# A change to a kernel

A Trainium2 kernel in raw Bass. Each change is traced through the code before it is run; then its result is given, and at the end why.

## The inputs

From the reference program:

~~~python
kernel_name = 'mk_seq_postln_d2_jaxref_r8_36e66a'
~~~

The reference program's inputs, by name, type and shape:

~~~text
L0_attn_x: float32 [4, 512, 512]
L0_attn_Wqkv: float32 [512, 384]
L0_attn_bqkv: float32 [384]
L0_attn_Wo: float32 [128, 512]
L0_attn_bo: float32 [512]
L0_ffn_gate_w: float32 [2048, 512]
L0_ffn_gate_scale: float32 [2048, 1]
L0_ffn_up_w: float32 [2048, 512]
L0_ffn_up_scale: float32 [2048, 1]
L0_ffn_down_w: float32 [512, 2048]
L0_ffn_down_scale: float32 [512, 1]
L1_attn_Wqkv: float32 [512, 384]
L1_attn_bqkv: float32 [384]
L1_attn_Wo: float32 [128, 512]
L1_attn_bo: float32 [512]
L1_ffn_w1: float32 [1376, 512]
L1_ffn_w2: float32 [1376, 512]
L1_ffn_w3: float32 [512, 1376]
~~~

## The kernel

This version passes the check below. Parts that the changes do not touch are left out, as marked.

~~~python
from contextlib import ExitStack
import numpy as np
import concourse.bass as bass
from concourse import mybir
F32 = mybir.dt.float32
F16 = mybir.dt.float16
BF16 = mybir.dt.bfloat16
F8 = mybir.dt.float8e4
I32 = mybir.dt.int32
ALU = mybir.AluOpType
ACT = mybir.ActivationFunctionType
AX = mybir.AxisListType
RMAX = bass.bass_isa.ReduceOp.max
P = 128
B, SEQ, H = 4, 512, 512
D = H // 4
KT = H // P
TT = SEQ // P
F0 = 2048
NT0 = F0 // P
F1 = 1376
NT1 = -(-F1 // P)
LASTROWS = F1 - (NT1 - 1) * P
# ... lines 24 to 26 left out
STRIPE = NT1 * P
SBLK = STRIPE // BLK
NSTR = 2 * KT * NT1 * P // STRIPE
# ... lines 30 to 37 left out
                -0.28444138169288635, -0.18477343022823334, -0.09105003625154495, 0.0,
                0.07958029955625534, 0.16093020141124725, 0.24611230194568634,
                0.33791524171829224, 0.44070982933044434, 0.5626170039176941,
                0.7229568362236023, 1.0], np.float32)
BOUNDS = (NF4[:-1] + NF4[1:]) * np.float32(0.5)
# ... lines 43 to 53 stand in the diff
def build(nc, io):
    ctx = ExitStack()
    with ctx:
        def sb(name, shape, dt=F32):
            return ctx.enter_context(nc.sbuf_tensor(name, shape, dt))
# ... lines 59 to 63 left out
        x_nat = sb("x_nat", [P, B * TT * H])
        xh = sb("xh", [P, KT, B * SEQ], F16)
        xl = sb("xl", [P, KT, B * SEQ], F16)
# ... lines 67 to 69 left out
        sring = sb("sring", [P, 2, SEQ])
        wqkv = sb("wqkv", [P, 1536])
        wo = sb("wo", [P, H])
        bo_bc = sb("bo_bc", [P, H])
        sc_bc = sb("sc_bc", [P, H])
# ... lines 75 to 80 left out
        g_sc = sb("g_sc", [P, NT0])
        u_sc = sb("u_sc", [P, NT0])
        g1_sc = sb("g1_sc", [P, NT1])
        u1_sc = sb("u1_sc", [P, NT1])
# ... lines 85 to 94 left out
        NAM = 2 * KT * NT1 * 2 + 2 * PBLK
# ... lines 96 to 103 left out
        tg = view(reg_t, 0, 4096, F16).rearrange("p (k f) -> p k f", k=KT)
        tu = view(reg_t, 4096, 4096, F16).rearrange("p (k f) -> p k f", k=KT)
        td = view(reg_t, 8192, 2048, F8).rearrange("p (k f) -> p k f", k=NT0)
        xs = view(reg_t, 10240, 2048)
        below = [view(reg_t, 10240 + 1024 * i, 1024, BF16) for i in range(2)]
        w3h = view(reg_t, 0, 2816, F16).rearrange("p (k f) -> p k f", k=NT1)
        w3l = view(reg_t, 2816, 2816, F16).rearrange("p (k f) -> p k f", k=NT1)
        hh1 = view(reg_t, 5632, 2816, F16).rearrange("p (k f) -> p k f", k=NT1)
        hl1 = view(reg_t, 8448, 2816, F16).rearrange("p (k f) -> p k f", k=NT1)
        w12h = view(reg_a, 0, 5632, F16).rearrange("p (s f) -> p s f", f=P)
        w12l = view(reg_a, 5632, 5632, F16).rearrange("p (s f) -> p s f", f=P)
# ... lines 115 to 141 left out
        bank = [ctx.enter_context(nc.psum_tensor(f"bank{i}", [P, 512], F32)) for i in range(8)]
# ... lines 143 to 145 left out
        g_ps, u_ps = bank[0:2], bank[2:4]
# ... lines 147 to 162 left out
        v_tern = sem("v_tern")
# ... lines 164 to 173 left out
        class AttnSems:
            def __init__(self, tag):
# ... lines 176 to 183 left out
                self.q_sb = sem(tag + "_q_sb")
                self.k_sb = sem(tag + "_k_sb")
                self.v_sb = sem(tag + "_v_sb")
# ... lines 187 to 192 left out
                self.y_rd = sem(tag + "_y_rd")
                self.ln = sem(tag + "_ln")
                self.xhi = sem(tag + "_xhi")
                self.xlo = sem(tag + "_xlo")
        class FfnSems:
            def __init__(self, tag):
                self.g_mm = sem(tag + "_g_mm")
                self.u_mm = sem(tag + "_u_mm")
# ... lines 201 to 203 left out
                self.silu = sem(tag + "_silu")
# ... lines 205 to 207 left out
                self.y_rd = sem(tag + "_y_rd")
                self.ln = sem(tag + "_ln")
# ... lines 210 to 212 left out
                self.xlo = sem(tag + "_xlo")
        class QuantSems:
            def __init__(self, tag):
# ... lines 216 to 222 left out
                self.tq_a = sem(tag + "_tq_a")
                self.tq_d = sem(tag + "_tq_d")
        at = [AttnSems(f"a{l}") for l in range(2)]
        ff = [FfnSems(f"f{l}") for l in range(2)]
        nf = QuantSems("nf")
# ... lines 228 to 249 left out
        def _(sp):
            sp.dma_start(wqkv[:, :].rearrange("p (k f) -> p k f", k=KT), io["wqkv"][0]).then_inc(s_w0, 16)
# ... lines 252 to 275 left out
            sp.wait_ge(at[0].y_mm, B * TT)
            sp.dma_start(wo[:, :], io["wo"][1]).then_inc(s_w1, 16)
            sp.wait_ge(at[0].xb, B * TT)
# ... lines 279 to 283 left out
            def copy_x(b):
                sp.wait_ge(ff[0].ln, b + 1)
                o = b * (TT * H)
                dst = x_nat[:, o:o + TT * H] if isinstance(b, int) else x_nat[:, bass.ds(o, TT * H)]
                sp.dma_start(dst, xs).then_inc(ff[0].xcp, 16)
# ... lines 289 to 291 left out
            sp.wait_ge(nf.rel, NB)
            load_stripe(1)
            with sp.Fori(1, B) as b:
                sp.wait_ge(nf.rel, b * (2 * NB))
                load_stripe(b * 2)
                copy_x(b - 1)
                sp.wait_ge(nf.rel, b * (2 * NB) + NB)
# ... lines 299 to 302 left out
            sp.wait_ge(nf.rel, NSTR * NB)
            load_w3(2, am3[0], s_am3[0])
            sp.wait_ge(nf.dq, NSTR)
# ... lines 306 to 310 left out
            for c in range(1, len(w3_part)):
                if c == 1:
                    sp.wait_ge(at[1].v_mm, B)
# ... lines 314 to 316 left out
            with sp.Fori(0, B) as b:
                sp.wait_ge(ff[1].ln, b + 1)
                sp.dma_start(io["out"][bass.ds(b, 1), :, :, :].rearrange("a p t f -> p (a t) f"),
                             x_nat[:, bass.ds(b * (TT * H), TT * H)].rearrange("p (t f) -> p t f", t=TT)
# ... lines 321 to 323 left out
        def _(pool):
# ... lines 325 to 333 left out
            def add_bo(l, b):
                a = at[l]
                for t in range(TT):
                    v = x_nat[:, (b * TT + t) * H:(b * TT + t + 1) * H]
# ... lines 338 to 344 left out
            def lo0(n, j):
                f = ff[0]
# ... lines 347 to 349 left out
            def norm_stripe(s):
                pool.wait_ge(s_nraw, 16 * (s + 1))
                v = nraw.rearrange("p (b c) -> p b c", c=BLK)
                r = rc[:, bass.ds(s * SBLK, SBLK)].unsqueeze(2).to_broadcast([P, SBLK, BLK])
                pool.tensor_tensor(v, v, r, ALU.mult).then_inc(nf.xn, 1)
            def add_x(b):
                f = ff[0]
                pool.wait_ge(f.y_rd, 4 * b + 4)
                for t in range(TT):
                    off = (b * TT + t) * H
                    xn = x_nat[:, bass.ds(off, H)] if not isinstance(b, int) else x_nat[:, off:off + H]
                    tile = xs[:, t * H:(t + 1) * H]
                    m = pool.tensor_tensor(tile, tile, xn, ALU.add)
                m.then_inc(f.xb, 1)
# ... lines 364 to 370 stand in the diff
                    if j == SPLIT:
                        norm_stripe(2 * b + 1)
                    if j == 1 and not first:
                        add_x(b - 1)
# ... lines 375 to 391 left out
            for b in range(B):
                pool.wait_ge(ff[0].xcp, 16 * (b + 1))
                pool.wait_ge(ff[0].xlo, 4 * (b + 1))
# ... lines 395 to 399 left out
            def body1(b, first):
                f = ff[1]
                for j in range(NT1):
                    n = b * NT1 + j
                    pool.wait_ge(f.hi, n + 1)
# ... lines 405 to 413 stand in the diff
                body1(b, False)
        @block.scalar
        def _(act):
            def load_xT(b):
# ... lines 418 to 426 left out
            def compare(m, c):
# ... lines 428 to 431 left out
                wait(act, v_tern, i - 1)
# ... lines 433 to 435 left out
            def q_evac(l, b):
                a, u = at[l], bufs[l]
                act.wait_ge(a.q_mm, b + 1)
                sc = SCALE if l == 0 else fac[:, 7:8]
                act.activation(u["qT"], q_ps[:, :], ACT.Identity, bias=bqs[:, l:l + 1], scale=sc).then_inc(a.q_sb, 1)
            def x_hi(a, kt, src, b):
                act.activation(xh[:, kt, bass.ds(b * SEQ, SEQ)] if not isinstance(b, int) else
                               xh[:, kt, b * SEQ:(b + 1) * SEQ], src[:, :], ACT.Copy, scale=XSCALE).then_inc(a.xhi, 1)
            def attention(l):
                a, u = at[l], bufs[l]
# ... lines 446 to 450 left out
                for b in range(B):
# ... lines 452 to 464 left out
                    if l == 1 and b == 0:
                        act.wait_ge(ff[0].xcp, 16 * B)
# ... lines 467 to 478 left out
                    elif l == 1:
                        last_x_hi(ff[0])
# ... lines 481 to 487 left out
            def last_x_hi(a):
                for kt in range(KT):
                    act.wait_ge(a.xt_mm, 4 * (B - 1) + kt + 1)
                    x_hi(a, kt, roll[kt], B - 1)
# ... lines 492 to 504 left out
            def w3_hi(c):
                t, half, b0, nb = w3_part[c]
                w = nb * BLK
                act.wait_ge(n3.dq, c + 1)
                if half == 0:
                    wait(act, n3.tq_mm, 8 * t)
                act.activation(n3h[:, half * STRIPE:half * STRIPE + w], nacc[:, 0:w], ACT.Copy).then_inc(n3.hi, 1)
            def w3_tq_hi(i):
                t, r, s0, ns = tq3_groups[i]
                act.wait_ge(n3.tq_mm, 2 * i + 1)
                act.activation(w3h[:, s0:s0 + ns, (2 * t + r) * P:(2 * t + r + 1) * P],
                               tq3_bank(i, 0)[:, :].bitcast(F16)[:, 0:ns * P].rearrange(
                                   "p (s f) -> p s f", f=P), ACT.Copy).then_inc(n3.tq_a, 1)
            def ffn0():
                f = ff[0]
                def tq_hi(s, j):
                    e = (j + 1) % 2
                    for i, (pb, s0, ns) in enumerate(((g_ps[e], 0, 8), (g_ps[1 - e], 8, 3))):
                        act.wait_ge(f.tq_mm, 4 * s + (1, 3)[i])
                        act.activation(w12h[:, bass.ds(s * NT1 + s0, ns), :],
                                       pb[:, :].bitcast(F16)[:, 0:ns * P].rearrange("p (s f) -> p s f", f=P),
                                       ACT.Copy).then_inc(nf.tq_a, 1)
                def body(b, first):
                    for j in range(NT0):
                        n = b * NT0 + j
                        half = int(j >= SPLIT)
                        s = 2 * b + half
                        act.wait_ge(f.g_mm, n + 1)
# ... lines 533 to 538 stand in the diff
                                act.wait_ge(nf.xn, s + 1)
                            m = s * NB + k
                            if not (first and half == 0 and k < 2):
                                act.wait_ge(nf.stt, m - 1)
                            act.activation(nrel[(k + half) % 2], nraw, ACT.Relu, scale=BIG,
                                           bias=-BIG * float(BOUNDS[k])).then_inc(nf.rel, 1)
# ... lines 545 to 552 stand in the diff
                            wait(act, f.tq_mm, 4 * sd if not (first and j == SPLIT) else 0)
                            act.activation(nhi, nacc, ACT.Copy).then_inc(nf.hi, 1)
                        if j == 2 and not first:
                            tq_hi(2 * b - 1, j)
                        if j == SPLIT + 2:
                            tq_hi(2 * b, j)
                        if j == 6 and not first:
                            for kt, pb in enumerate((g_ps[1], u_ps[1], g_ps[0], u_ps[0])):
# ... lines 561 to 565 left out
                act.wait_ge(nf.dq, NSTR)
                act.wait_ge(f.tq_mm, 4 * (NSTR - 1))
                act.activation(nhi, nacc, ACT.Copy).then_inc(nf.hi, 1)
                tq_hi(NSTR - 1, NT0 - 1)
            def ffn1():
                f = ff[1]
                def body(b, first):
                    for j in range(NT1):
                        n = b * NT1 + j
                        act.wait_ge(f.g_mm, n + 1)
                        if not first or j >= 2:
# ... lines 577 to 596 stand in the diff
                        relus_w3(3, 0, NB)
                        w3_hi(3)
                        for i in range(4, 8):
                            w3_tq_hi(i)
                body(0, True)
# ... lines 602 to 608 left out
        def _(pe):
            def operands(l, b):
                if l == 0:
                    return [(wqkv[:, :].rearrange("p (k f) -> p k f", k=KT), xT, 0)]
                wh = wq_h.rearrange("p (k f) -> p k f", k=KT)
                wl = wq_l.rearrange("p (k f) -> p k f", k=KT)
                return [(wh, xh, b * SEQ), (wh, xl, b * SEQ), (wl, xh, b * SEQ)]
            def project_qk(l, b):
                a = at[l]
                if l == 0:
                    pe.wait_ge(s_xT, 16 * (b + 1))
                else:
                    pe.wait_ge(ff[0].xlo, 4 * (b + 1))
                passes = operands(l, b)
                np_ = KT * len(passes)
                for part, (ps, mm, used) in enumerate(((q_ps, a.q_mm, a.q_sb), (k_ps, a.k_mm, a.k_sb))):
                    wait(pe, used, b)
                    i = 0
                    for kt in range(KT):
                        for w, x, c0 in passes:
                            m = pe.matmul(ps[:, :], w[:, kt, part * D:(part + 1) * D], x[:, kt, c0:c0 + SEQ],
                                          start=(i == 0), stop=(i == np_ - 1))
                            i += 1
                    m.then_inc(mm, 1)
            def project_v(l, b):
                a = at[l]
                passes = operands(l, b)
                np_ = KT * len(passes)
                wait(pe, a.v_sb, b)
                for t in range(TT):
                    i = 0
                    for kt in range(KT):
                        for w, x, c0 in passes:
                            m = pe.matmul(v_ps[:, t * D:(t + 1) * D], x[:, kt, c0 + t * P:c0 + (t + 1) * P],
# ... lines 643 to 645 left out
            def transpose_x(src, done, banks, kts):
                for kt in kts:
                    for t in range(TT):
                        m = pe.transpose(banks[kt][:, t * P:(t + 1) * P], src[:, t * H + kt * P:t * H + (kt + 1) * P],
                                         idf[:, :])
                    m.then_inc(done, 1)
            def attention(l):
                a, u = at[l], bufs[l]
                project_qk(l, 0)
                project_v(l, 0)
                for b in range(B):
                    pe.wait_ge(a.q_sb, b + 1)
                    pe.wait_ge(a.k_sb, b + 1)
                    if l == 1 and b == 0:
                        pe.wait_ge(ff[0].y_rd, 4 * B)
                    for t in range(TT):
                        wait(pe, a.y_rd, 4 * (b - 1) + t + 1)
                        pe.matmul(roll[t][:, :], u["qT"][:, t * P:(t + 1) * P], u["kT"], start=True,
# ... lines 664 to 669 stand in the diff
                        pe.matmul(misc_ps[:, 0:3], ones[:, :], asum3[:, :], start=True, stop=True).then_inc(t_misc, 1)
                    if l == 1 and b == 1:
                        pe.wait_ge(v_diag, 1)
                        pe.wait_ge(a.o_sb, b)
                        for t in range(2):
# ... lines 675 to 677 left out
                    pe.wait_ge(a.exp, 4 * b + 4)
                    for kt in range(KT):
                        for t in range(TT):
                            m = pe.transpose(roll[kt][:, t * P:(t + 1) * P], u["pr"][:, t, kt * P:(kt + 1) * P],
                                             idf[:, :])
# ... lines 683 to 688 stand in the diff
                    if l == 1 and b == 1:
                        pe.wait_ge(v_sc1, 1)
                    for kt in range(KT):
                        pe.wait_ge((a.pt_a, a.pt_d)[kt % 2], 2 * b + kt // 2 + 1)
                        m = pe.matmul(o_ps[:, :], u["v"][:, kt * D:(kt + 1) * D], u["pT"][:, kt, :],
                                      start=(kt == 0), stop=(kt == KT - 1))
                    m.then_inc(a.o_mm, 1)
                    if b >= 1:
                        pe.wait_ge(a.ln, b)
                        transpose_x(x_nat[:, (b - 1) * TT * H:b * TT * H], a.xt_mm, roll, range(KT))
                    elif l == 1:
                        pe.wait_ge(ff[0].xcp, 16 * B)
                        transpose_x(x_nat[:, (B - 1) * TT * H:B * TT * H], ff[0].xt_mm, roll, range(KT))
                    pe.wait_ge(a.o_sb, b + 1)
                    for t in range(TT):
                        if l == 1 and b == 0:
                            pe.wait_ge(ff[0].xlo, 4 * (B - 1) + t + 1)
# ... lines 706 to 711 stand in the diff
                transpose_x(x_nat[:, (B - 1) * TT * H:B * TT * H], a.xt_mm, roll, range(KT))
            def ffn0():
                f = ff[0]
                def down(n, j):
                    pe.wait_ge(f.lo, n + 1)
                    pe.ldweights(hring[:, j % 4, 0:P], tile_position=(0, 0))
                    pe.wait_ge(v_tern, 12)
                    for part, ring in enumerate((hring, lring)):
                        for t in range(TT):
                            m = pe.matmul(y_ps[t][:, :], ring[:, j % 4, t * P:(t + 1) * P], td[:, j, :],
                                          start=(j == 0 and part == 0), stop=(j == NT0 - 1 and part == 1))
                    m.then_inc(f.d_mm, 1)
                def tq(s, j, n, full):
                    e = (j + 1) % 2
                    pe.wait_ge(nf.lo, s + 1)
                    for i, (pb, src, s0, ns, used, d) in enumerate(
                            ((g_ps[e], nhi, 0, 8, f.silu, 0), (u_ps[e], nlo, 0, 8, f.h, 0),
                             (g_ps[1 - e], nhi, 8, 3, f.silu, 1), (u_ps[1 - e], nlo, 8, 3, f.h, 1))):
                        pe.wait_ge(used, n + d)
                        for k in range(ns):
                            m = pe.transpose(pb[:, :].bitcast(F16)[:, k * P:(k + 1) * P],
# ... lines 733 to 770 stand in the diff
                        if j == SPLIT + 2:
                            tq(2 * b, j, n, True)
                        if j == 6 and not first:
                            pe.wait_ge(f.ln, b)
                            for kt, (pb, used, d) in enumerate(((g_ps[1], f.silu, 0), (u_ps[1], f.h, 0),
                                                                (g_ps[0], f.silu, 1), (u_ps[0], f.h, 1))):
                                pe.wait_ge(used, n + d)
# ... lines 778 to 780 left out
                    body(b, False)
                for j in (NT0 - 2, NT0 - 1):
                    down((B - 1) * NT0 + j, j)
                tq(NSTR - 1, NT0 - 1, B * NT0 - 1, True)
# ... lines 785 to 813 stand in the diff
                            if half:
                                pe.wait_ge(f.silu, NT1)
                                pe.wait_ge(f.h, NT1)
                                transpose_w3(range(4, 8))
                            for used in (n3.tq_a, n3.tq_d):
                                pe.wait_ge(used, 4 * (half + 1))
                            down(b, half * 2 * P, 2 * P, half)
                    else:
                        pe.wait_ge(f.y_rd, 4 * b)
                        down(b, 0, H, 1)
                def down(b, c0, w, last):
                    for j in range(NT1):
                        rows = P if j < NT1 - 1 else LASTROWS
                        pe.wait_ge(f.lo, b * NT1 + j + 1)
                        for part, (hp, wp) in enumerate(((hh1, w3h), (hh1, w3l), (hl1, w3h))):
                            for t in range(TT):
                                m = pe.matmul(y_ps[t][:, c0:c0 + w], hp[0:rows, j, t * P:(t + 1) * P],
                                              wp[0:rows, j, c0:c0 + w],
                                              start=(j == 0 and part == 0), stop=(j == NT1 - 1 and part == 2))
                        if last:
                            m.then_inc(f.d_mm, 1)
                def transpose_w3(groups):
                    for i in groups:
                        t, r, s0, ns = tq3_groups[i]
                        if i % 4 == 0:
                            pe.wait_ge(n3.lo, 2 * t + 2)
                        for part, (src, used) in enumerate(((n3h, n3.tq_a), (n3l, n3.tq_d))):
                            wait(pe, used, i - 1)
                            for k in range(ns):
                                c = r * F1 + (s0 + k) * P
                                m = pe.transpose(tq3_bank(i, part)[:, :].bitcast(F16)[:, k * P:(k + 1) * P],
# ... lines 845 to 853 left out
            pe.wait_ge(nf.tq_a, 2 * NSTR)
            pe.wait_ge(nf.tq_d, 2 * NSTR)
# ... lines 856 to 859 left out
        def _(dve):
# ... lines 861 to 871 left out
            def tern(m, c):
# ... lines 873 to 876 left out
                STT(out=tern_dst(m, c), in0=raw2[n % 2], scalar=thr[:, m, 0:1], in1=below[i % 2], op0=ALU.is_ge,
                    op1=ALU.subtract, **tern_mode(m)).then_inc(v_tern, 1)
# ... lines 879 to 920 left out
            def layernorm(src, dst, done):
                ln_stats(src)
                ln_rsqrt()
                ln_apply(src, dst, done)
            def x_lo(a, kt, src, b):
                c = slice(b * SEQ, (b + 1) * SEQ) if isinstance(b, int) else bass.ds(b * SEQ, SEQ)
                STT(out=xl[:, kt, c], in0=src[:, :], scalar=XSCALE, in1=xh[:, kt, c], op0=ALU.mult,
                    op1=ALU.subtract).then_inc(a.xlo, 1)
            def attention(l):
                a, u = at[l], bufs[l]
                def k_evac(b):
                    dve.wait_ge(a.k_mm, b + 1)
                    if l == 0:
                        TS(u["kT"], k_ps[:, :], bcol[:, 0, 1:2], None, ALU.add).then_inc(a.k_sb, 1)
                    else:
                        TS(u["kT"], k_ps[:, :], fac[:, 6:7], bcol[:, 1, 1:2], ALU.mult, ALU.add).then_inc(a.k_sb, 1)
                def v_evac(b):
# ... lines 938 to 942 left out
                    if l == 0:
                        TTo(out, src, bias, ALU.add).then_inc(a.v_sb, 1)
                    else:
                        STT(out=out, in0=src, scalar=fac[:, 6:7], in1=bias, op0=ALU.mult,
                            op1=ALU.add).then_inc(a.v_sb, 1)
                def tile(b):
                    return lambda t: x_nat[:, (b * TT + t) * H:(b * TT + t + 1) * H]
                k_evac(0)
                v_evac(0)
                for b in range(B):
# ... lines 953 to 957 left out
                    if b >= 1:
                        layernorm(tile(b - 1), tile(b - 1), a.ln)
                    elif l == 1:
                        xs_tile = lambda t: xs[:, t * H:(t + 1) * H]
                        dve.wait_ge(ff[0].xb, B)
                        layernorm(xs_tile, xs_tile, ff[0].ln)
# ... lines 964 to 975 left out
                    if l == 1 and b == 0:
                        dve.wait_ge(ff[0].xcp, 16 * B)
# ... lines 978 to 985 left out
                    if b >= 1:
                        for kt in range(KT):
                            dve.wait_ge(a.xhi, 4 * (b - 1) + kt + 1)
                            x_lo(a, kt, roll[kt], b - 1)
                    elif l == 1:
                        last_x_lo(ff[0])
# ... lines 992 to 1000 left out
                    for t in range(TT):
                        dve.wait_ge(a.y_mm, 4 * b + t + 1)
                        dve.wait_ge(a.xb, 4 * b + t + 1)
                        STT(out=tile(b)(t), in0=roll[t][:, :], scalar=rinv[:, t:t + 1], in1=tile(b)(t), op0=ALU.mult,
                            op1=ALU.add).then_inc(a.y_rd, 1)
                    if l == 0 and b in (1, 2):
                        tern(b - 1, 2)
                        tern(b - 1, 3)
# ... lines 1009 to 1015 stand in the diff
                    x_lo(a, kt, roll[kt], B - 1)
            def stt(ph, k, w, slot, m):
                dve.wait_ge(ph.rel, m + 1)
                if k == 0:
# ... lines 1020 to 1028 left out
            def ffn0():
                f = ff[0]
                def nf_lo(s):
                    dve.wait_ge(nf.hi, s + 1)
                    TTo(nlo, nacc, nhi, ALU.subtract).then_inc(nf.lo, 1)
                    dve.drain()
                def tq_lo(s, j):
                    e = (j + 1) % 2
                    for i, (pb, s0, ns) in enumerate(((u_ps[e], 0, 8), (u_ps[1 - e], 8, 3))):
                        dve.wait_ge(f.tq_mm, 4 * s + (2, 4)[i])
                        dve.tensor_copy(w12l[:, bass.ds(s * NT1 + s0, ns), :],
                                        pb[:, :].bitcast(F16)[:, 0:ns * P].rearrange("p (s f) -> p s f", f=P)
                                        ).then_inc(nf.tq_d, 1)
                def tile_of(t):
                    return xs[:, t * H:(t + 1) * H]
                def scale_y(b):
                    dve.wait_ge(f.d_mm, NT0 * (b + 1))
                    for t in range(TT):
                        TTo(tile_of(t), y_ps[t][:, :], sc_bc[:, :], ALU.mult).then_inc(f.y_rd, 1)
                def body(b, first):
                    for j in range(NT0):
                        n = b * NT0 + j
                        half = int(j >= SPLIT)
                        s = 2 * b + half
                        dve.wait_ge(f.u_mm, n + 1)
                        dve.wait_ge(f.silu, n + 1)
                        STT(out=sring[:, j % 2, :], in0=u_ps[j % 2][:, :], scalar=u_sc[:, j:j + 1],
                            in1=sring[:, j % 2, :], op0=ALU.mult, op1=ALU.mult).then_inc(f.h, 1)
                        if j == SPLIT or (j == 0 and not first):
                            nf_lo(s - 1)
                        if not first:
                            if j == 1:
                                scale_y(b - 1)
                            if j == 3:
                                dve.wait_ge(f.xb, b)
                                ln_stats(tile_of)
                            if j == 4:
# ... lines 1066 to 1076 stand in the diff
                            w12_scales()
                        elif j == 10:
                            split_wqkv1()
                        share = SHARE_0 if first and half == 0 else SHARE[half]
                        k0 = sum(share[:j])
                        for k in range(k0, k0 + share[j]):
                            stt(nf, k, STRIPE, (k + half) % 2, s * NB + k)
# ... lines 1084 to 1086 left out
                        if j in (SPLIT - 1, NT0 - 1):
                            cols = am[:, bass.ds(s * SBLK, SBLK)]
                            dequant(nf, cols, SBLK)
                        if j == 2 and not first:
                            tq_lo(2 * b - 1, j)
                        if j == SPLIT + 2:
                            tq_lo(2 * b, j)
                        if j == 6 and not first:
                            for kt, pb in enumerate((g_ps[1], u_ps[1], g_ps[0], u_ps[0])):
# ... lines 1096 to 1102 left out
                tq_lo(NSTR - 1, NT0 - 1)
# ... lines 1104 to 1110 left out
            def w3_dequant(c):
                t, _, b0, nb = w3_part[c]
                k0 = 8 * SBLK + t * PBLK + b0
                dequant(n3, am[:, k0:k0 + nb], nb)
            def w3_lo(c):
                _, half, _, nb = w3_part[c]
                w, cs = nb * BLK, half * STRIPE
                dve.wait_ge(n3.hi, c + 1)
                TTo(n3l[:, cs:cs + w], nacc[:, 0:w], n3h[:, cs:cs + w], ALU.subtract).then_inc(n3.lo, 1)
                dve.drain()
            def w3_tq_lo(i):
                t, r, s0, ns = tq3_groups[i]
                dve.wait_ge(n3.tq_mm, 2 * i + 2)
                dve.tensor_copy(w3l[:, s0:s0 + ns, (2 * t + r) * P:(2 * t + r + 1) * P],
                                tq3_bank(i, 1)[:, :].bitcast(F16)[:, 0:ns * P].rearrange(
                                    "p (s f) -> p s f", f=P)).then_inc(n3.tq_d, 1)
            def ffn1():
                f = ff[1]
                def out_view(v):
                    return v.rearrange("q (t p r) -> q t r p", t=2, r=2)
                def residual(b):
                    dve.wait_ge(f.d_mm, NT1 * (b + 1))
                    off0 = b * (TT * H)
                    def xv(t):
                        o = off0 + t * H
                        return x_nat[:, o:o + H] if isinstance(o, int) else x_nat[:, bass.ds(o, H)]
                    for t in range(TT):
                        tmp = ytmp[:, t * H:(t + 1) * H]
                        TTo(tmp, y_ps[t][:, :], sc_bc[:, :], ALU.mult).then_inc(f.y_rd, 1)
                    dve.drain()
                    for t in range(TT):
                        tmp = ytmp[:, t * H:(t + 1) * H].rearrange("q (t r p) -> q t r p", t=2, r=2)
                        TTo(out_view(xv(t)), tmp, out_view(xv(t)), ALU.add)
                    dve.drain()
                    layernorm(xv, xv, f.ln)
                    dve.drain()
                def body(b, first):
                    for j in range(NT1):
                        n = b * NT1 + j
                        dve.wait_ge(f.u_mm, n + 1)
                        dve.wait_ge(f.silu, n + 1)
# ... lines 1152 to 1171 stand in the diff
                        steps_w3(3, 0, NB)
                        w3_dequant(3)
                        w3_lo(3)
                        for i in range(4, 8):
                            w3_tq_lo(i)
# ... lines 1177 to 1180 left out
            def split_wqkv1():
# ... lines 1182 to 1184 left out
                dve.wait_ge(at[0].v_mm, B)
# ... lines 1186 to 1193 left out
            def block_scales(c0, nr, nb, r0):
                v, n = am[:, c0:c0 + nr * nb], nr * nb
                TS(rc[:, c0:c0 + n], v, 1e-38, None, ALU.max)
# ... lines 1197 to 1199 left out
                dve.reciprocal(rc[:, c0:c0 + n], rc[:, c0:c0 + n])
# ... lines 1201 to 1204 left out
            def w12_scales():
                block_scales(0, 2 * NT1, 8, 0)
                TTo(tmp16[:, 0:NT1], rp2[:, 0:NT1], rp2[:, NT1:2 * NT1], ALU.mult)
                dve.drain()
                dve.tensor_reduce(fac[:, 8:9], tmp16[:, 0:NT1], AX.X, ALU.max).then_inc(v_init, 1)
                dve.drain()
            def w3_scales():
# ... lines 1212 to 1218 left out
                block_scales(8 * SBLK, 2, PBLK, 2 * NT1)
# ... lines 1220 to 1223 left out
                TS(g1_sc[:, :], rp2[:, 0:NT1], 2.0 ** -(WBITS + XS_BITS), None, ALU.mult)
                TS(u1_sc[:, :], rp2[:, NT1:2 * NT1], 2.0 ** -(WBITS + XS_BITS), fac[:, 11:12], ALU.mult, ALU.mult)
# ... lines 1226 to 1240 left out
            TTo(tmp16[:, 0:NT0], g_sc[:, :], u_sc[:, :], ALU.mult)
            dve.drain()
            dve.tensor_reduce(fac[:, 0:1], tmp16[:, 0:NT0], AX.X, ALU.max, apply_absolute_value=True
# ... lines 1244 to 1251 left out
            dve.drain()
            attention(0)
            ffn0()
            dve.memset(n3h[:, PAIR:NATW], 0.0)
# ... lines 1256 to 1262 stand in the diff
    import numpy as _np
    import concourse.bacc as _bacc
    from concourse import mybir as _mybir
    from concourse.bass_utils import run_bass_kernel_spmd as _run
    inp = {k: _np.asarray(v) for k, v in inputs.items()}
    c = _np.ascontiguousarray
    x = inp["L0_attn_x"].reshape(B * SEQ, H)
    pad = ((0, NT1 * P - F1), (0, 0))
    def nat_tiles(w):
        t = _np.pad(w, pad).reshape(NT1, P, H).transpose(1, 0, 2).reshape(P, 4, STRIPE)
        return t.transpose(1, 0, 2)
    arrays = {
        "x_nat_in": c(x.reshape(B, TT, P, H).transpose(0, 2, 1, 3)),
        "x_T_in": c(x.reshape(B, SEQ, KT, P).transpose(0, 3, 2, 1)),
        "wqkv0_in": c(inp["L0_attn_Wqkv"].reshape(KT, P, 3 * D).transpose(1, 0, 2)),
        "wqkv1_in": c(inp["L1_attn_Wqkv"].reshape(KT, P, 3 * D).transpose(1, 0, 2).reshape(P, -1)),
# ... lines 1279 to 1282 left out
        "gsc_in": c(inp["L0_ffn_gate_scale"].reshape(NT0, P).T),
        "usc_in": c(inp["L0_ffn_up_scale"].reshape(NT0, P).T),
        "dsc_in": c(inp["L0_ffn_down_scale"].reshape(1, H)),
        "gate_T_in": c(inp["L0_ffn_gate_w"].T.reshape(KT, P, F0)),
        "up_T_in": c(inp["L0_ffn_up_w"].T.reshape(KT, P, F0)),
        "down_T_in": c(inp["L0_ffn_down_w"].T.reshape(KT, KT, P, H).transpose(0, 2, 1, 3)),
# ... lines 1289 to 1294 left out
    out = nc.dram_tensor("out", (B, P, TT, H), F32, kind="ExternalOutput").ap()
    def rows(v):
        return v.unsqueeze(0).to_broadcast([P, v.shape[0]])
    io = {
# ... lines 1299 to 1303 left out
        "tern": [[ap["gate_T_in"][k] for k in range(KT)], [ap["up_T_in"][k] for k in range(KT)],
                 [ap["down_T_in"][k] for k in range(KT)]],
# ... lines 1306 to 1310 left out
    return c(got.transpose(0, 2, 1, 3)).reshape(B, SEQ, H)
~~~

## The check

Each version is built for the chip and then run in the instruction-level simulator with its race detector on. The run must end, and the outputs must be finite and agree with the reference within bounds. A version can fail by a data race, a semaphore race, a deadlock, NaN or inf, wrong values, a read of memory that it has not written, or a refusal by the build. The simulator fills memory that was never written with NaN and refuses most reads of bytes that still belong to an earlier tile.

## Change 1, to the kernel above

~~~diff
--- before.py
+++ after.py
@@ -43,11 +43,11 @@
 STEPS = NF4[1:] - NF4[:-1]
 NB = len(BOUNDS)
 BIG = 2.0 ** 60
-SHARE_0 = [0, 0, 0, 1, 2, 3, 3, 3, 3]
+SHARE_0 = [0, 0, 0, 0, 1, 3, 3, 4, 4]
 SHARE = [[0, 1, 2, 1, 2, 2, 1, 3, 3, 0, 0, 0, 0, 0, 0, 0], [0, 0, 0, 0, 0, 0, 0, 0, 0, 0, 2, 2, 3, 3, 3, 2]]
 SPLIT = 9
 SHARE_A = [(0, 2), (2, 3), (2, 3), (0, 3)]
-SHARE_F = [[3, 3, 3, 3, 3, 0, 0, 0, 0, 0, 0], [0, 0, 0, 0, 0, 2, 3, 3, 2, 2, 3]]
+SHARE_F = [[0, 0, 2, 3, 3, 3, 4, 0, 0, 0, 0], [0, 0, 0, 0, 0, 0, 0, 2, 3, 3, 3]]
 def relus_by(share, j):
     n = sum(share[:j + 1])
     return min(NB, n + 1) if n else 0
@@ -364,7 +364,7 @@
             def body(b, first):
                 for j in range(NT0):
                     lo0(b * NT0 + j, j)
-                    if j == (2 if first else 0):
+                    if j == (3 if first else 0):
                         if first:
                             pool.wait_ge(v_rc, 1)
                         norm_stripe(2 * b)
@@ -405,9 +405,9 @@
                     pool.tensor_tensor(hl1[:, j, :], sring[:, j % 2, :],
                                        hh1[:, j, :], ALU.subtract).then_inc(f.lo, 1)
                     if first:
-                        if j == 0:
+                        if j == 2:
                             norm_w3(2)
-                        if j == 6:
+                        if j == 8:
                             norm_w3(3)
             body1(0, True)
             with pool.Fori(1, B) as b:
@@ -533,6 +533,8 @@
                         wait(act, f.lo, n - 1 if not first or j >= 2 else 0)
                         act.activation(sring[:, j % 2, :], g_ps[j % 2][:, :], ACT.Silu,
                                        scale=g_sc[:, j:j + 1]).then_inc(f.silu, 1)
+                        if first and j == 3:
+                            last_x_hi(at[0])
                         share = SHARE_0 if first and half == 0 else SHARE[half]
                         for k in range(sum(share[:j]), sum(share[:j + 1])):
                             if k == 0:
@@ -545,8 +547,6 @@
                         act.wait_ge(f.h, n + 1)
                         wait(act, f.d_mm, n - 3 if not first or j >= 4 else 0)
                         act.activation(hring[:, j % 4, :], sring[:, j % 2, :], ACT.Copy).then_inc(f.hi, 1)
-                        if first and j == 1:
-                            last_x_hi(at[0])
                         if j == SPLIT or (j == 0 and not first):
                             sd = s - 1
                             act.wait_ge(nf.dq, sd + 1)
@@ -577,20 +577,22 @@
                             act.wait_ge(f.lo, n - 1 if j else n)
                         act.activation(sring[:, j % 2, :], g_ps[j % 2][:, :], ACT.Silu,
                                        scale=g1_sc[:, j:j + 1]).then_inc(f.silu, 1)
+                        if first and j == 3:
+                            last_x_hi(at[1])
                         act.wait_ge(f.h, n + 1)
                         act.activation(hh1[:, j, :], sring[:, j % 2, :], ACT.Copy).then_inc(f.hi, 1)
-                        if first and j == 1:
-                            last_x_hi(at[1])
                         if first:
-                            if j in (0, 5):
-                                w3_hi(j // 5)
+                            if j in (2, 7):
+                                w3_hi((j - 2) // 5)
                             for c in (1, 2):
                                 k0, k1 = relus_by(SHARE_F[c - 1], j - 1), relus_by(SHARE_F[c - 1], j)
                                 relus_w3(c, k0, k1 - k0)
-                            if j in (8, 9):
-                                w3_tq_hi(2 * (j - 8))
-                                w3_tq_hi(2 * (j - 8) + 1)
+                            if j == 10:
+                                w3_tq_hi(0)
+                                w3_tq_hi(1)
                     if first:
+                        w3_tq_hi(2)
+                        w3_tq_hi(3)
                         k0 = relus_by(SHARE_F[1], NT1 - 1)
                         relus_w3(2, k0, NB - k0)
                         w3_hi(2)
@@ -664,6 +666,8 @@
                                   stop=True).then_inc(a.s_mm, 1)
                     if b + 1 < B:
                         project_qk(l, b + 1)
+                    else:
+                        ffn_ahead(l, 0)
                     if l == 0 and b == 1:
                         pe.wait_ge(v_misc, 1)
                         pe.wait_ge(a.o_sb, b)
@@ -683,6 +687,8 @@
                         m.then_inc(a.t_mm, 1)
                     if b + 1 < B:
                         project_v(l, b + 1)
+                    else:
+                        ffn_ahead(l, 1)
                     wait(pe, a.o_sb, b)
                     if l == 0 and b == 1:
                         pe.wait_ge(v_misc, 2)
@@ -706,6 +712,53 @@
                         wait(pe, a.xlo, 4 * (b - 1) + t + 1)
                         pe.matmul(roll[t][:, :], u["oT"][:, t * P:(t + 1) * P], wo[:, :], start=True,
                                   stop=True).then_inc(a.y_mm, 1)
+            def gate_up0(b, j, first, parts=(0, 1)):
+                f, n, c0 = ff[0], b * NT0 + j, b * SEQ
+                for k in parts:
+                    ps, w, mm, used, tqs = ((g_ps[j % 2], tg, f.g_mm, f.silu, nf.tq_a),
+                                            (u_ps[j % 2], tu, f.u_mm, f.h, nf.tq_d))[k]
+                    if not first or j >= 2:
+                        pe.wait_ge(used, n - 1)
+                    if j in (SPLIT + 3, SPLIT + 4):
+                        pe.wait_ge(tqs, 2 * (2 * b) + j - SPLIT - 2)
+                    if j in (3, 4) and not first:
+                        pe.wait_ge(tqs, 2 * (2 * b - 1) + j - 2)
+                    if j in (7, 8) and not first:
+                        pe.wait_ge(f.xlo, 4 * (b - 1) + 2 * (j - 7) + k + 1)
+                    i = 0
+                    for kt in range(KT):
+                        for x in (xh, xl):
+                            xv = x[:, kt, bass.ds(c0, SEQ)] if not first else x[:, kt, 0:SEQ]
+                            m = pe.matmul(ps[:, :], w[:, kt, j * P:(j + 1) * P], xv,
+                                          start=(i == 0), stop=(i == 2 * KT - 1))
+                            i += 1
+                    m.then_inc(mm, 1)
+            def gate_up1(b, j, first, parts=(0, 1)):
+                f, n, c0 = ff[1], b * NT1 + j, b * SEQ
+                for part in parts:
+                    ps, s0, mm, used = ((g_ps[j % 2], 0, f.g_mm, f.silu),
+                                        (u_ps[j % 2], KT * NT1, f.u_mm, f.h))[part]
+                    if not first or j >= 2:
+                        pe.wait_ge(used, n - 1 if j else n)
+                    i = 0
+                    for kt in range(KT):
+                        for w, x in ((w12h, xh), (w12h, xl), (w12l, xh)):
+                            xv = x[:, kt, bass.ds(c0, SEQ)] if not first else x[:, kt, 0:SEQ]
+                            m = pe.matmul(ps[:, :], w[:, s0 + KT * j + kt, :], xv,
+                                          start=(i == 0), stop=(i == 3 * KT - 1))
+                            i += 1
+                    m.then_inc(mm, 1)
+            def ffn_ahead(l, j):
+                if j == 0:
+                    pe.wait_ge(at[l].xlo, 4)
+                    if l == 0:
+                        pe.wait_ge(v_tern, 8)
+                    pe.wait_ge(at[l].q_sb, B)
+                    pe.wait_ge(at[l].v_sb, B)
+                    (gate_up0, gate_up1)[l](0, 0, True)
+                else:
+                    pe.wait_ge(at[l].k_sb, B)
+                    (gate_up0, gate_up1)[l](0, 1, True, (0,))
             def last_transpose_x(a, y_rd):
                 pe.wait_ge(y_rd, 4 * B)
                 pe.wait_ge(a.ln, B)
@@ -733,38 +786,23 @@
                                              src[:, (s0 + k) * P:(s0 + k + 1) * P], idh[:, :])
                         m.then_inc(f.tq_mm, 1)
                 def body(b, first):
-                    c0 = b * SEQ
                     for j in range(NT0):
                         n = b * NT0 + j
-                        if j == 0:
+                        if j == 0 and not first:
                             pe.wait_ge(at[0].xlo, 4 * (b + 1))
-                            pe.wait_ge(v_tern, 8)
-                        for ps, w, mm, used, tqs, k in ((g_ps[j % 2], tg, f.g_mm, f.silu, nf.tq_a, 0),
-                                                        (u_ps[j % 2], tu, f.u_mm, f.h, nf.tq_d, 1)):
-                            if not first or j >= 2:
-                                pe.wait_ge(used, n - 1)
-                            if j in (SPLIT + 3, SPLIT + 4):
-                                pe.wait_ge(tqs, 2 * (2 * b) + j - SPLIT - 2)
-                            if j in (3, 4) and not first:
-                                pe.wait_ge(tqs, 2 * (2 * b - 1) + j - 2)
-                            if j in (7, 8) and not first:
-                                pe.wait_ge(f.xlo, 4 * (b - 1) + 2 * (j - 7) + k + 1)
-                            i = 0
-                            for kt in range(KT):
-                                for x in (xh, xl):
-                                    xv = x[:, kt, bass.ds(c0, SEQ)] if not first else x[:, kt, 0:SEQ]
-                                    m = pe.matmul(ps[:, :], w[:, kt, j * P:(j + 1) * P], xv,
-                                                  start=(i == 0), stop=(i == 2 * KT - 1))
-                                    i += 1
-                            m.then_inc(mm, 1)
-                        if first and j == 1:
+                        if not (first and j < 2):
+                            gate_up0(b, j, first)
+                        elif j == 1:
+                            gate_up0(b, j, first, (1,))
+                        if first and j == 3:
                             last_transpose_x(at[0], at[0].y_rd)
-                        if j >= 2 or not first:
+                        if first and j == 4:
+                            pe.wait_ge(at[0].xlo, 4 * B)
+                            down(0, 0)
+                            down(1, 1)
+                        if j >= 4 or not first:
                             if j == 2:
-                                if first:
-                                    pe.wait_ge(at[0].xlo, 4 * B)
-                                else:
-                                    pe.wait_ge(f.y_rd, 4 * b)
+                                pe.wait_ge(f.y_rd, 4 * b)
                             down(n - 2, (j - 2) % NT0)
                         if j == 2 and not first:
                             tq(2 * b - 1, j, n, True)
@@ -785,29 +823,20 @@
             def ffn1():
                 f = ff[1]
                 def body(b, first):
-                    c0 = b * SEQ
                     for j in range(NT1):
                         n = b * NT1 + j
-                        if j == 0:
+                        if j == 0 and not first:
                             pe.wait_ge(at[1].xlo, 4 * (b + 1))
-                        for ps, s0, mm, used in ((g_ps[j % 2], 0, f.g_mm, f.silu),
-                                                 (u_ps[j % 2], KT * NT1, f.u_mm, f.h)):
-                            if not first or j >= 2:
-                                pe.wait_ge(used, n - 1 if j else n)
-                            i = 0
-                            for kt in range(KT):
-                                for w, x in ((w12h, xh), (w12h, xl), (w12l, xh)):
-                                    xv = x[:, kt, bass.ds(c0, SEQ)] if not first else x[:, kt, 0:SEQ]
-                                    m = pe.matmul(ps[:, :], w[:, s0 + KT * j + kt, :], xv,
-                                                  start=(i == 0), stop=(i == 3 * KT - 1))
-                                    i += 1
-                            m.then_inc(mm, 1)
-                        if first and j == 1:
+                        if not (first and j < 2):
+                            gate_up1(b, j, first)
+                        elif j == 1:
+                            gate_up1(b, j, first, (1,))
+                        if first and j == 3:
                             last_transpose_x(at[1], at[1].y_rd)
-                        if first and j == 7:
+                        if first and j == 9:
                             pe.wait_ge(at[1].xlo, 4 * B)
                             transpose_w3((0, 1))
-                        if first and j == 8:
+                        if first and j == 10:
                             transpose_w3((2, 3))
                     if first:
                         for half in range(2):
@@ -1009,7 +1038,10 @@
                         for m, c in (((0, 0), (0, 1)), ((0, 2), (0, 3), (1, 0)))[b - 1]:
                             absmax(m, c)
                     dve.drain()
-                layernorm(tile(B - 1), tile(B - 1), a.ln)
+            def last_layernorm(l):
+                def tile(t):
+                    return x_nat[:, ((B - 1) * TT + t) * H:((B - 1) * TT + t + 1) * H]
+                layernorm(tile, tile, at[l].ln)
             def last_x_lo(a):
                 for kt in range(KT):
                     dve.wait_ge(a.xhi, 4 * (B - 1) + kt + 1)
@@ -1066,11 +1098,13 @@
                                 ln_rsqrt()
                             if j == 5:
                                 ln_apply(tile_of, tile_of, f.ln)
-                        elif j == 0:
+                        elif j == 1:
+                            last_layernorm(0)
+                        elif j == 2:
+                            last_x_lo(at[0])
                             tern(2, 2)
                             tern(2, 3)
-                        elif j == 1:
-                            last_x_lo(at[0])
+                        elif j == 3:
                             for c in range(1, 4):
                                 absmax(1, c)
                             dve.drain()
@@ -1152,20 +1186,25 @@
                         STT(out=sring[:, j % 2, :], in0=u_ps[j % 2][:, :], scalar=u1_sc[:, j:j + 1],
                             in1=sring[:, j % 2, :], op0=ALU.mult, op1=ALU.mult).then_inc(f.h, 1)
                         if first and j == 1:
-                            last_x_lo(at[1])
+                            last_layernorm(1)
+                            w3_dequant(0)
                         if j == 1 and not first:
                             residual(b - 1)
                         if first:
-                            if j in (0, 5):
-                                w3_lo(j // 5)
+                            if j in (2, 7):
+                                w3_lo((j - 2) // 5)
                             for c in (1, 2):
                                 steps_w3(c, sum(SHARE_F[c - 1][:j]), SHARE_F[c - 1][j])
-                            if j == 4:
+                            if j == 2:
+                                last_x_lo(at[1])
+                            if j == 6:
                                 w3_dequant(1)
-                            if j in (8, 9):
-                                w3_tq_lo(2 * (j - 8))
-                                w3_tq_lo(2 * (j - 8) + 1)
+                            if j == 10:
+                                w3_tq_lo(0)
+                                w3_tq_lo(1)
                     if first:
+                        w3_tq_lo(2)
+                        w3_tq_lo(3)
                         steps_w3(2, sum(SHARE_F[1]), NB - sum(SHARE_F[1]))
                         w3_dequant(2)
                         w3_lo(2)
@@ -1256,7 +1295,6 @@
             dve.memset(n3l[:, PAIR:NATW], 0.0)
             dve.drain()
             attention(1)
-            w3_dequant(0)
             ffn1()
     return nc
 def kernel(**inputs):
~~~

### Trace

1. Hunks in order.
- Constants: `SHARE_0` and `SHARE_F` are redistributed.
- Pool: first `norm_stripe(0)` moves j=2→3, `norm_w3(2)` 0→2, `norm_w3(3)` 6→8.
- Act: `last_x_hi` moves to j=3, between silu and the `f.h` wait. `w3_hi(0/1)` go to j=2/7. `w3_tq_hi(0,1)` go to j=10 and (2,3) after the loop.
- PE: `ffn_ahead(l,0/1)` is added in attention at b=3. `gate_up0/1` are factored out. `last_transpose_x` moves to j=3. Downs 0 and 1 go to j=4 and w3 transposes to j=9/10.
- DVE: the last layernorm moves to FFN j=1, `last_x_lo` and the terns to j=2, absmax and `w12_scales` to j=3, `w3_dequant(0)` to ffn1 j=1.

2. Share sums. `SHARE_0` = 1+3+3+4+4 = 15 = NB, finished at j=8, where `if j in (SPLIT - 1, ...)` dequantises. `SHARE_F[0]` = 2+3+3+3+4 = 15, finished at j=6, where `w3_dequant(1)` follows the steps. `SHARE_F[1]` = 2+3+3+3 = 11; the tail `steps_w3(2, 11, 4)` completes it. Act tail: `relus_by` gives min(15,12)=12, leaving 3. Both sides total 15.

3. Does `ffn_ahead` overwrite live PSUM? `g_ps, u_ps = bank[0:2], bank[2:4]`. Part 0 writes banks 0 and 2 after `q_sb` and `v_sb` reach B; `(0, 1, True, (0,))` writes bank 1 after `k_sb` reaches B. Bank 3 is left to `gate_up(..., (1,))` in the body, after PE waited `a.o_sb, b + 1` = 4. The q/k/v/o bank assignment is in left-out lines 143 to 145, but the waits name one evacuation per bank in exactly the order q, k, v, o. Can those waits be met? project_qk and project_v for batch 3 are issued at b=2, so at b=3 only DVE and Act work that is already fed is required.

4. Operands read ahead. Layer 0 reads `xh/xl[:, kt, 0:SEQ]`; `at[0].xlo` ≥ 4 means batch 0 was written in iteration b=1, each x_lo following its x_hi. `tg/tu` need `v_tern` 8; `tern(b-1, 2)` and `tern(b-1, 3)` at b=1,2 finish the gate and up matrices, if the chunks 0 and 1 in unprinted lines come first as before. DVE at b=2 needs only `y_mm` up to 12, issued before PE enters b=3. Layer 1 reads `w12h/w12l`; PE waited `nf.tq_a` and `nf.tq_d` at 2*NSTR. Batch 0 of `xh` holds layer 1's attention output once `at[1].xlo` ≥ 4.

5. Early `g_mm`/`u_mm` no longer mean that PE finished attention. Who relied on it? Act's `silu(0)` writes `sring`, its own tensor, and reads bank 0. Act's write of `hh1[:, 0, :]` in `reg_t`, which could alias attention buffers, waits `f.h` 1. DVE gives that only after its b=3 loop waited `y_mm` up to 16, so all PE attention reads are complete. `hring` sits behind the same `f.h` wait. That chain closes it.

6. Layer 0 first trips. DVE j=0: h=1. DVE j=1: h=2, layernorm, `ln`=4. The attention loop ends in `dve.drain()` at b=3, so x_nat is complete. PE j=2 needs silu/h 1; j=3 needs 2, then transposes into roll after `y_rd` 16 and `ln` 4. Act j=2 waits h=3; DVE gives it before blocking in `last_x_lo`. Act j=3: `g_mm` 4 is issued before the transposes, `f.lo` 2 exists, silu=4, then `last_x_hi`. DVE then completes `last_x_lo` and the terns (`v_tern` 12). No cycle.

7. PE j=4: gate/up need silu/h 3, then `at[0].xlo` 16 frees the roll banks; `down(0)` needs `f.lo` 1 and `v_tern` 12; then down 1 and down 2. Could the four-slot `hring` lock? Act j=4 needs `d_mm` ≥ 1, and silu(4) needs `f.lo` 3; h0 to h3 occupy slots 0 to 3. `down(0)` needs nothing from trip 4's hi. `lo0`'s wait is in lines 347 to 349, but `lring` is indexed `j % 4` as well. Downs stay in order 0,1,2,..., so `d_mm` numbering and `start=(j == 0 and part == 0)` hold.

8. First dequantisation. Act j=4 relu 0 waits `nf.xn` 1. Pool gives it after `lo0(3)`, which needs hi 4 from Act j=3, and `v_rc` from DVE j=3 (`w12_scales`). DVE j=3 needs silu 4, issued before Act reaches j=4. At j=7, relus 7..10: relu 10 waits stt 9, that is steps 0..8; DVE performs 7..10 in the same trip after h. It does not lock.

9. ffn0 later batches: `if j == 0 and not first` keeps `xlo` 4(b+1), reaching 16 at b=3. `y_rd` 4b remains at j=2 for b≥1. The `tqs` and `f.xlo` formulas in `gate_up0` match the removed ones.

10. Layer 1, j=1..3. DVE j=1: layernorm, then `w3_dequant(0)`. Act j=2: hi(2), `w3_hi(0)` on dq=1, relus 0..2. DVE j=2: `w3_lo(0)` reads `nacc` before `steps_w3(1,0,2)` overwrites it, with a drain between. Relu 2 needs step 0, which precedes `last_x_lo`. Act thus reaches j=3 and supplies xhi. PE's transposes need only `ln` 4 from DVE j=1.

11. w3 transposes. j=6: steps 11..14, dequant, dq=2. j=7: Act `w3_hi(1)`, DVE `w3_lo(1)`, `n3.lo`=2. PE j=9 waits `xlo` 16 and `n3.lo` 2, then groups 0,1. PE j=10 issues gate/up first, then group 2 needs `tq_a/tq_d` ≥ 1 and group 3 ≥ 2; Act and DVE do 0 and 1 in j=10, then 2 and 3 after the loop. `down` waits 4. `w3_hi(2)` waits `tq_mm` 8, so `n3h` is not overwritten early; `w3_lo(2)` follows n3.hi.

12. Pool `norm_w3(2)` after lo(2): chunk 2's relus start at j=7. `norm_w3(3)` at j=8 follows chunk 1's last relu at j=6. SP's load waits are partly left out, but both normalisations move later, chunk 2's along with its consumers; chunk 3's relus and steps stay after the loop.

13. The riskiest access is `ffn_ahead` writing banks 0 to 2 during attention b=3. It is closed by `pe.wait_ge(at[l].q_sb, B)`, the `v_sb` line and the `k_sb` line; buffer reuse is closed by DVE's `y_mm` waits before `f.h`. No fault was found; the residual risk lies in unprinted bank and alias lines. The forecast is that the version passes.

Verdict before the run: it passes the check (chance of passing: 85 in 100).

### Result

The version passed the check.

## Why change 1 passed

A near version deadlocked:

~~~text
DeadlockException: Deadlock detected!
simulate(): machine quiescent with 55 timeline(s) still parked — deadlock:
  core 0 I-1446: parked on SemWait { wait: SyncWait { sync_type: semaphore, id: 214, ant_name: Some("n3_stt"), wait_mode: sem_ge_imm, wait_value: Some(16), wait_reg: None }, receive_overhead_ns: 8 }
  core 0 I-187: parked on SemWait { wait: SyncWait { sync_type: semaphore, id: 213, ant_name: Some("n3_rel"), wait_mode: sem_ge_imm, wait_value: Some(30), wait_reg: None }, receive_overhead_ns: 0 }
[cut]
~~~

From that version to this one:

~~~diff
--- before.py
+++ after.py
@@ -1189,6 +1189,4 @@
                             last_layernorm(1)
                             w3_dequant(0)
-                        if first and j == 2:
-                            last_x_lo(at[1])
                         if j == 1 and not first:
                             residual(b - 1)
@@ -1198,4 +1196,6 @@
                             for c in (1, 2):
                                 steps_w3(c, sum(SHARE_F[c - 1][:j]), SHARE_F[c - 1][j])
+                            if j == 2:
+                                last_x_lo(at[1])
                             if j == 6:
                                 w3_dequant(1)
~~~

The riskiest place is trip j=2 of the first batch in `ffn1`. `relus_by(SHARE_F[0], 2)` gives min(15, 2+1) = 3, so Act must issue relus 0, 1 and 2 of chunk 1 before it reaches j=3, where `last_x_hi(at[1])` now stands. With two `nrel` slots, relu 2 needs DVE's step 0. DVE's `last_x_lo` waits for `at[1].xhi`, which that same `last_x_hi` supplies. The passing version calls `steps_w3` first and `last_x_lo(at[1])` after it, so Act is released.

The near version had `last_x_lo(at[1])` ahead of `steps_w3`. Its message shows a wait for `n3_stt` at 16. Chunk 0 accounts for 15 steps, so relu 2 of chunk 1 is m = 17, and the `m - 1` form printed for `nf.stt` gives 16. DVE had finished 15 and was likely parked on `xhi`; that entry is cut. The wait for `n3_rel` at 30 = 2·15 is likely a load or a normalisation waiting for the whole of chunk 1. The message names neither engine.

The deciding rule comes from the code: each engine runs its own list in order, and two queues must not each hold the other's release behind a wait. Layer 0 escapes because `SHARE_0` has no relu before j=4.

The trace in hindsight. The forecast was right. Step 10 decided it: "Relu 2 needs step 0, which precedes `last_x_lo`" is exactly the order the near version lacked. Shares of 15, 15 and 11, the 12 relus before the tail, and the waits of 8 and 4 all recount. Step 3 inferred the bank order from the waits. Step 4 assumed the early ternary chunks, step 7 the wait in `lo0`, and step 8 the source of `v_rc`; those lines are left out. Step 10 also rests on the unprinted body of `relus_w3`, which the near version's message supports. The pass settles these doubts for the simulator only; a chip run is not run.

To carry over. When work that waits on another engine is moved into a loop sharing a two-slot ring with that engine, check that the ring steps which let the other engine reach its producing line are issued before the new wait.
